# A change to a kernel

A Trainium2 kernel in raw Bass. Each change is traced through the code before it is run; then its result is given, and at the end why.

## The inputs

From the reference program:

~~~python
kernel_name = 'mk_decoder_preln_d1_seqx_r8_3f6fa4'
~~~

The reference program's inputs, by name, type and shape:

~~~text
x: float32 [16, 256, 128]
ctx_1024: float32 [16, 64, 128]
L0_attn_Wq: float32 [128, 128]
L0_attn_Wk: float32 [128, 128]
L0_attn_Wv: float32 [128, 128]
L0_attn_Wo: float32 [128, 128]
L0_attn_gamma: float32 [128]
L0_attn_beta: float32 [128]
L0_xattn_Wk: float32 [128, 128]
L0_xattn_Wv: float32 [128, 128]
L0_xattn_bv: float32 [128]
L0_xattn_Wq: float32 [128, 128]
L0_xattn_bq: float32 [128]
L0_xattn_Wo: float32 [128, 128]
L0_xattn_bo: float32 [128]
L0_ffn_Wr: float32 [128, 8]
L0_ffn_br: float32 [8]
L0_ffn_W1: float32 [8, 128, 512]
L0_ffn_b1: float32 [8, 512]
L0_ffn_W2: float32 [8, 512, 128]
L0_ffn_b2: float32 [8, 128]
~~~

## The kernel

This version passes the check below. Parts that the changes do not touch are left out, as marked.

~~~python
import concourse.bass as bass
from concourse import mybir
from contextlib import ExitStack
from typing import NamedTuple
F32 = mybir.dt.float32
F32R = mybir.dt.float32r
BF16 = mybir.dt.bfloat16
ALU = mybir.AluOpType
ACT = mybir.ActivationFunctionType
AX = mybir.AxisListType
P = 128
B, S, E = 16, 256, 128
C = 64
H, D = 16, 8
NE, F = 8, 512
FB = F // P
TOK = 2 * S
NT = TOK // P
NP = B * S // TOK
NG, NJ = 4, 4
ROWS = 4 * D
# ... lines 22 to 26 left out
YB = 3
PG = 3
CHUNKS = NE * FB
# ... lines 30 to 33 left out
class Step(NamedTuple):
    name: str
    n: int
    buf: str
    pe: float = None
    act: float = None
    dve: float = None
    pool: float = None
    sp: float = None
# ... lines 43 to 123 left out
    Step("YT", 0, "m", pe=11.01, dve=10.01, sp=0.5),
]
FIRST = [
# ... lines 127 to 132 stand in the diff
    Step("constants", 0, "-", pool=0.5),
    Step("Q", 0, "u", pe=0.75, act=0.75, dve=0.5),
    Step("xwk", 0, "y", pe=1, act=1.5, dve=0.75),
    Step("K", 0, "m", pe=1.25, act=1.25, dve=1, sp=0.25),
    Step("xwq", 0, "-", dve=1.5),
    Step("cT", 0, "t", pe=1.5, act=1.75, dve=1.25),
    Step("gwo", 0, "u", pe=1.75, dve=2),
# ... lines 140 to 146 stand in the diff
    Step("MAX", 1, "t", pe=3, dve=3),
    Step("w1r", 2, "-", act=3.25, pool=1.5),
    Step("MAX", 2, "s", pe=3.25, dve=3.25),
# ... lines 150 to 159 left out
    Step("MT", 0, "m", pe=5, dve=5.25, sp=0.75),
# ... lines 161 to 172 left out
    Step("MT", 1, "m", pe=8.25, dve=7.5, sp=1),
# ... lines 174 to 176 left out
    Step("w1", 0, "y", pe=9, act=8.25, dve=9.5),
# ... lines 178 to 191 left out
    Step("BT", 1, "u", pe=12, dve=8.75),
    Step("SC", 12, "s", pe=12.25, act=9.5, pool=5.25),
    Step("SC", 13, "t", pe=12.5, act=9.75, pool=5.5),
# ... lines 195 to 201 stand in the diff
    Step("T1", 1, "t", pe=14, act=11.5, dve=9.75),
    Step("SA", 4, "-", dve=14, pool=7),
    Step("BT", 2, "m", pe=14.25, dve=10),
    Step("w2", 0, "-", act=14.5, pool=7.25),
    Step("BT", 3, "v", pe=14.5, dve=10.75),
    Step("TA", 0, "u", pe=14.75, act=11.75, dve=10.25),
    Step("Q", 1, "s", pe=15, act=12, dve=11.25),
    Step("NA", 4, "-", act=15),
    Step("w2", 1, "-", act=15.25, pool=8),
    Step("K", 1, "t", pe=15.25, act=12.25, dve=10.5, sp=2),
    Step("V", 1, "y", pe=15.5, dve=13),
    Step("w2", 2, "-", act=15.5, pool=8.25),
    Step("WO", 0, "u", pe=15.75, dve=11.5),
    Step("w1", 1, "t", pe=16, act=12.5, dve=12),
    Step("w1", 2, "v", pe=16.25, act=12.75, dve=12.25),
    Step("w1", 3, "m", pe=16.5, act=13.25, dve=12.5),
    Step("w1", 4, "s", pe=16.75, act=13.5, dve=12.75),
# ... lines 219 to 223 left out
    Step("w2", 3, "-", act=18, pool=8.5),
# ... lines 225 to 242 left out
    Step("MT", 2, "u", pe=21.75, dve=19, sp=2.25),
    Step("XO", 0, "m", pe=22, dve=18.25),
    Step("XO", 1, "y", pe=22.25, dve=18.75),
    Step("w1", 5, "s", pe=22.5, act=17.25, dve=19.5),
    Step("w1", 6, "v", pe=22.75, act=17.5, dve=19.75),
    Step("w1", 7, "y", pe=23, act=17.75, dve=20),
# ... lines 249 to 253 left out
    Step("MT", 3, "v", pe=24.5, dve=21.25, sp=2.5),
    Step("SC", 16, "s", pe=24.75, act=19.25, pool=8.75),
    Step("SC", 17, "t", pe=25, act=19.5, pool=9),
# ... lines 257 to 264 stand in the diff
BY_HI = ("xwk", "xwv", "xwo", "wr", "cT", "kp", "vp", "ka", "vo", "w1")
FILL = {("BT", 2): 1, ("BT", 3): 1, ("K", 0): 2, ("MAX", 0): 3, ("MAX", 7): 4, ("MAX", 8): 1, ("MAX", 20): 1, ("MAX", 21): 2, ("MAX", 22): 2, ("MT", 1): 2, ("MT", 2): 1, ("MT", 3): 1, ("PT", 0): 1, ("Q", 0): 1, ("SC", 0): 2, ("SC", 1): 1, ("SC", 2): 2, ("SC", 17): 5, ("SC", 18): 3, ("SC", 19): 1, ("T1", 0): 1, ("T2", 0): 1, ("T3", 0): 1, ("TA", 0): 1, ("TA", 1): 2, ("V", 0): 1, ("bias", 0): 2, ("cT", 0): 1, ("gwo", 0): 3, ("ka", 0): 1, ("kp", 0): 5, ("w1", 5): 2, ("w1", 6): 2, ("xwk", 0): 1, ("xwo", 0): 2}
PER = {"T1": 1, "Q": 1, "K": 1, "V": 1, "MAX": 12, "MT": 2, "SC": 16}
BUFFERS = "stmuvy"
NO_BUFFER = "-"
class Phase:
    KINDS = [("W", "A", "Z"), ("X", "A", "Z"), ("X", "A", "Z", "G"), ("X", "A", "G"), ("X", "G"), ("G",)]
    LOOP, ROUNDS = 2, NP - 3
    def __init__(self, kind, g=None, f=None, a=None, z=None):
# ... lines 274 to 276 left out
        self.before = {b: sum(self.count(k, b) * (self.ROUNDS if k == self.LOOP else 1) for k in range(kind))
                       for b in BUFFERS}
# ... lines 279 to 283 left out
        self.first = kind == 0
        self.last = kind == 4
# ... lines 286 to 300 left out
    def find(self, name, n=0):
        return next(s for s in self.all if s[0:2] == (name, n))
    def z_pair(self, name, n):
        return n // PER[name] if self.first else self.z
# ... lines 305 to 322 left out
def bass_decoder_layer(nc, x, ctx_in, wq, wk, wv, wo, gamma, beta, xwk, xwv, xbv, xwq, xbq, xwo, xbo,
                       wr, br, w1, b1, w2, b2, out):
    x_v = x.rearrange("b (t p) e -> p (b t) e", p=P)
# ... lines 326 to 328 left out
    with ctx:
# ... lines 330 to 333 left out
        def sem(name):
            return ctx.enter_context(nc.semaphore(name))
# ... lines 336 to 355 left out
        w2_hi = sb("w2_hi", [P, CHUNKS, E], F32R)
        w2_lo = sb("w2_lo", [P, CHUNKS, E], F32R)
        ka_hi = sb("ka_hi", [P, NP * P], F32R)
        ka_lo = sb("ka_lo", [P, NP * P], F32R)
        vo_hi = sb("vo_hi", [P, NP, E], F32R)
        vo_lo = sb("vo_lo", [P, NP, E], F32R)
        x_t = sb("x_t", [P, NT, E])
        x_r = sb("x_r", [P, NT, E])
# ... lines 364 to 369 left out
        ln = sb("ln", [P, NT, E])
        tT_hi = sb("tT_hi", [P, TOK], F32R)
        tT_lo = sb("tT_lo", [P, TOK], F32R)
        qk = sb("qk", [P, 4, TOK], F32R)
# ... lines 374 to 379 stand in the diff
        prob = sb("prob", [P, PG, NJ, 3 * P])
        attT = sb("attT", [P, 2, 2, S])
        rden = sb("rden", [P, NT, H])
        att = ln
        x1 = sb("x1", [P, NT, E])
# ... lines 385 to 393 left out
        sums = sb("sums", [P, 2, NT, E])
# ... lines 395 to 398 left out
        xT_hi, xT_lo = ({n: w[:, k * P:(k + 1) * P] for k, n in enumerate(("xwk", "xwv", "xwo"))}
# ... lines 400 to 404 left out
        y_sb = sb("y_sb", [P, YB, TOK])
        br_row = x1[0:1, 2, E // 2:E // 2 + NE]
        acc = sb("acc", [P, TOK])
        cell_rows = acc[0:ROWS, :].rearrange("p (a s) -> p a s", a=2)
        gate_b = sb("gate_b", [P, NE, TOK])
        stage = gate_b
        c_in = prob[:, 0, :, :].rearrange("p j t -> p (j t)")[:, 0:NP * E].rearrange("p (n e) -> p n e", e=E)
        b1_pairs = w2_lo[:, CHUNKS - 8:CHUNKS, :].rearrange("p c e -> p (c e)")
        xbo_pair, centre_r, share_r, ones_r = (w2_hi[:, CHUNKS - 4 + k, :] for k in range(4))
        whole = prob[:, 1, :, :].rearrange("p j t -> p (j t)")[:, 0:2 * F + E]
# ... lines 415 to 433 left out
        sbuf_s = ps("sbuf_s", [P, NJ, TOK])
        sbuf_m = ps("sbuf_m", [P, TOK])
        h_ps = ps("h_ps", [P, 2, TOK])
        y_ps = ps("y_ps", [P, TOK])
        ps_of = {"s": sbuf_s[:, 0, :], "t": sbuf_s[:, 2, :], "m": sbuf_m[:, :],
# ... lines 439 to 458 stand in the diff
        set_free = sem("set_free")
        table_hi = sem("table_hi")
        w2_hi_made = sem("w2_hi_made")
# ... lines 462 to 468 left out
        free = {b: sem(f"free_{b}") for b in BUFFERS}
# ... lines 470 to 473 left out
        hi_made = {k: sem(f"hi_made_{k}") for k in "zab"}
        stacked = sem("stacked")
        nm_stacked = [sem(f"nm_stacked_{b}") for b in range(2)]
        nm_cleared = sem("nm_cleared")
        cells_made = sem("cells_made")
        cells_loaded = sem("cells_loaded")
# ... lines 480 to 498 left out
        block = ctx.enter_context(nc.Block())
        def filled(eng, ph, step):
            eng.wait_ge(full[step.buf], ph.fill(step) + 1)
# ... lines 502 to 507 stand in the diff
            return prob[:, n % 16 // 2 % PG, 2 * (n % 2):2 * (n % 2) + 2, :]
        def blocks(ap, first):
            b = ap.rearrange("p (c t) -> p c t", t=P)
            return b[:, 0:3:2, :] if first else b[:, 1, :]
# ... lines 512 to 517 left out
        def as_w2(ap):
            return ap.rearrange("p n f -> p (n f)").rearrange("p (c d) -> p c d", d=E)
        SPLIT = {"T1": ("z", 0, 3), "Q": ("z", 1, 3), "K": ("z", 2, 3),
                 "TA": ("a", 0, 4), "T2": ("a", 1, 4), "PT": ("a", 2, 4), "T3": ("a", 3, 4)}
        SPLIT_BUF = {"T1": (tT_hi, tT_lo), "Q": (q_hi, q_lo), "K": (k_hi, k_lo), "TA": (tT_hi, tT_lo),
# ... lines 523 to 529 left out
        CELL_DMAS = 8
        Y_USER = [max(k for k in range(-NE, e) if (k % NE) % YB == e % YB) for e in range(NE)]
        SQUARE = {"wo": 3, "xwk": 4, "xwv": 5, "xwo": 6}
        def hi_wait(eng, ph, s):
            k, at, n = SPLIT[s.name]
            pair = ph.z_pair(s.name, s.n) if k == "z" else ph.a
            eng.wait_ge(hi_made[k if k == "z" else ph.chain(s.n)], pair * n + at + 1)
        def z_rows(ph, n):
            return (uT_hi, uT_lo) if ph.first and n else (tT_hi[:, :], tT_lo[:, :])
        def split_bufs(ph, s):
            return z_rows(ph, s.n) if s.name == "T1" else [v[:, :] for v in SPLIT_BUF[s.name]]
        def split_words(ph, s):
            if s.name not in SPLIT_HALVES:
                return slice(0, TOK)
            ks = ph.tiles(s.n)
            return slice(ks[0] * P, (ks[-1] + 1) * P)
        @block.sync
        def _(sp):
            def row(v):
                return v.rearrange("(a e) -> a e", a=1)
            sp.dma_start(x_t[:, :, :], x_v[:, 0:NT, :]).then_inc(x_loaded, 16)
            for n, w in enumerate([wq, wk, wv]):
                sp.dma_start(w_in[:, n, :], w).then_inc(wq_loaded, 16)
            for n, v in enumerate([gamma, beta, xbv, xbq]):
                sp.dma_start(vec_rows[n:n + 1, :], row(v)).then_inc(wq_loaded, 16)
            for n, w in enumerate([wo, xwk, xwv, xwo, xwq]):
                sp.dma_start(w_in[:, 3 + n, :], w).then_inc(w_loaded, 16)
            sp.dma_start(bias_rows[:, :], b2).then_inc(w_loaded, 16)
# ... lines 558 to 579 stand in the diff
                    for a, dst in enumerate((qs, ks)):
                        sp.dma_start(words(dst[r, :, :]).rearrange("p g (b s) -> p (g b) s", s=S),
                                     cell_rows[11:ROWS:4, a, :].unsqueeze(1).to_broadcast([6, 2 * NG, S]))\
                          .then_inc(cells_loaded, 16)
            def spread_gates(ph):
                drained(sp, ph, "GT")
                sp.sem_inc(sp_turn, 1)
                if ph.g is not None:
# ... lines 588 to 591 left out
            def step(ph, s):
                name, n = s[0:2]
                if name == "K":
# ... lines 595 to 608 stand in the diff
                    if ph.parts == ("G",):
                        for h, b in enumerate(LAST_BANKS):
                            sp.wait_ge(free[b], ph.before[b] + 1)
                            sp.dma_start(out_v[:, ph.g * NT + 2 * h:ph.g * NT + 2 * h + 2, :], kept[:, 2 * h:2 * h + 2, :])\
                              .then_inc(stored, 16)
                    else:
# ... lines 615 to 640 stand in the diff
            pool.memset(ident[:, :], 0.0).then_inc(ident_made, 1)
            pool.wait_ge(ident_made, 1)
            pool.affine_select(out=ident[:, :], in_=ident[:, :], compare_op=ALU.not_equal, fill=1.0, base=0,
# ... lines 644 to 652 left out
            pool.affine_select(out=causal[:, :, :], in_=causal[:, :, :], compare_op=ALU.is_ge, fill=MASKED,
                               base=0, pattern=[[0, NG], [-1, P]], channel_multiplier=1).then_inc(filler_made, 1)
            steps_done = [0]
            def mark(ins):
                steps_done[0] += 1
                ins.then_inc(pool_step, 1)
            def settle():
                pool.wait_ge(pool_step, steps_done[0])
            def constants():
# ... lines 662 to 665 left out
                pool.affine_select(out=centre, in_=centre, compare_op=ALU.not_equal, fill=1.0 - 1.0 / P,
                                   base=0, pattern=[[-1, P]], channel_multiplier=1).then_inc(base_made, 1)
                pool.wait_ge(base_made, 3)
# ... lines 669 to 674 stand in the diff
                pool.memset(v_t[:, :, :, :], 0.0).then_inc(mask_base, 1)
                pool.wait_ge(mask_base, 6)
                pool.memset(v_t[:, :, :, D:D + 1], 1.0).then_inc(const_made, 1)
                pool.memset(cp[:, :, :], 0.0).then_inc(const_made, 1)
                pool.memset(zeros[:, :, :], 0.0).then_inc(const_made, 1)
            def cells():
# ... lines 681 to 693 left out
            def mask(ph, s):
                drained(pool, ph, "SC", s.n)
# ... lines 696 to 699 left out
            def inverse_deviation(k, at, ks, on):
                w = slice(ks[0], ks[-1] + 1)
# ... lines 702 to 715 left out
            count, first, second = power[:, 0, :], power[:, 1, :], power[:, 2, :]
# ... lines 717 to 754 left out
            def weigh(ph, e):
# ... lines 756 to 758 left out
                if e == 0:
                    if ph.g is None:
                        pool.wait_ge(cells_loaded, 16 * CELL_DMAS)
                    if ph.g is not None:
                        filled(pool, ph, ph.find("YT"))
                    pool.tensor_tensor(acc[:, :], y, gate_b[:, e, :], ALU.mult).then_inc(summed, 1)
                else:
                    mark(pool.tensor_tensor(y, y, gate_b[:, e, :], ALU.mult))
                    settle()
                    pool.wait_ge(summed, ph.f * NE + e)
                    pool.tensor_tensor(acc[:, :], acc[:, :], y, ALU.add).then_inc(summed, 1)
            def step(ph, s):
# ... lines 771 to 785 left out
                if name == "w1r":
                    c = slice(2 * n, 2 * n + 2)
                    pool.wait_ge(w1_hi_made, n + 1)
                    pool.tensor_tensor(w1_lo[:, c, :], stage[:, c, :], w1_hi[:, c, :], ALU.subtract).then_inc(w1_lo_made, 1)
                if name == "w2":
                    c = slice(8 * n, 8 * n + 8)
# ... lines 792 to 797 stand in the diff
                    constants()
                if name == "cells":
                    cells()
            def body(ph):
# ... lines 802 to 804 left out
                settle()
# ... lines 806 to 810 left out
        def _(pe):
# ... lines 812 to 817 left out
            for n in range(3):
                pe.transpose(sbuf_s[:, n, 0:P], w_in[:, n, :], ident[:, :])
            pe.transpose(sbuf_s[:, 3, 0:4], vec_rows[:, :], ident[0:4, 0:4]).then_inc(set_full, 1)
            pe.wait_ge(filler_made, 2)
            pe.wait_ge(set_free, 1)
            def transposes(dst, src, ks=range(NT)):
                for k in ks:
                    last = pe.transpose(dst[:, k * P:(k + 1) * P], src[:, k, :], ident[:, :])
                return last
# ... lines 827 to 829 left out
            def project_wide(buf, t_hi, t_lo, w, ks=range(NT)):
                for k in ks:
                    t = slice(k * P, (k + 1) * P)
# ... lines 833 to 836 left out
            def project_rows(dst, t_hi, t_lo, w_hi, w_lo, ks=range(NT)):
                for k in ks:
                    w = slice(k * P, (k + 1) * P)
# ... lines 840 to 843 left out
            def heads_of(ph, n):
                return range(NJ) if ph.f is not None else range(2 * (n % 2), 2 * (n % 2) + 2)
            def max_scores(ph, m):
                pair, n = ph.z_pair("MAX", m), m % 12
                b, kind = divmod(n // 2, 3)
                tile = 2 * b + (kind > 0)
                js = heads_of(ph, n)
# ... lines 851 to 867 stand in the diff
                        rows = slice(CELL * c, CELL * (c + 1))
                        for j in js:
                            t = slice(CELL * j, CELL * (j + 1))
                            diagonal = sbuf_s[rows, j, :].rearrange("p (g s) -> p g s", s=width)
                            last = pe.matmul(diagonal[:, :, width - P + CELL * c:width - P + CELL * (c + 1)],
# ... lines 873 to 877 left out
                for j in js:
                    diagonal = sbuf_s[:, j, :].rearrange("p (g s) -> p g s", s=width)[:, :, width - P:width]
                    last = pe.matmul(diagonal, ident_bf[:, :], causal[:, 0:len(gs), :],
                                     start=False, stop=True, skip_group_check=True)
                return last
            def scores(ph, n):
# ... lines 884 to 897 stand in the diff
            def values(ph, n, dst):
                b, u = divmod(n, 2)
                for v in range(2):
                    pe.wait_ge(prob_made, ph.a * 16 + 4 * n + 2 * v + 2)
                    for first in (True, False):
                        tile = v_t[:, 2 * b + (not first), :, :].rearrange("p h w -> p (h w)")
                        for j in range(NJ):
                            o = dst[VW * j:VW * (j + 1), :]
                            c = ((2 * u * NJ) + 2 * j + v) * VW - v * VW // 2
                            last = pe.matmul(o[:, 0:S] if first else o[:, P:S], tile[:, c:c + VW],
                                             blocks(prob[:, (2 * n + v) % PG, j, :], first),
                                             start=first and v == 0, stop=True, skip_group_check=not (first and v == 0))
                return last
            def step(ph, s):
                name, n, buf = s[0:3]
                quad = name in ("MAX", "SC") and ph.f is not None
# ... lines 914 to 916 left out
                if not (isinstance(before, int) and before == 0):
                    pe.wait_ge(free[buf], before)
                dst = ps_of[buf]
                if ph.f is None:
                    for _ in range(FILL.get((name, n), 0)):
# ... lines 922 to 928 stand in the diff
                if name in ("Q", "K"):
                    drained(pe, ph, "T1", n)
                    w = "QK".index(name)
                    last = three(dst, wT_hi[:, w, :], wT_lo[:, w, :], *z_rows(ph, n))
                if name == "V":
                    drained(pe, ph, "T1", n)
                    if ph.first:
# ... lines 936 to 938 left out
                if quad:
                    odd = ph.find(name, n + 1)
                    behind = ph.fill(odd)
                    if not (isinstance(behind, int) and behind == 0):
                        pe.wait_ge(free["t"], behind)
# ... lines 944 to 946 left out
                if name == "MT":
                    drained(pe, ph, "MAX", 6 * n + 4)
                    drained(pe, ph, "MAX", 6 * n + 5)
# ... lines 950 to 955 stand in the diff
                    if ph.find("PV", 2 * b).buf != ph.find("PV", 2 * b + 1).buf:
                        drained(pe, ph, "PV", 2 * b)
                    drained(pe, ph, "PV", 2 * b + 1)
                    for u in range(2):
                        last = pe.transpose(dst[:, u * P:(u + 1) * P], attT[:, b, u, k * P:(k + 1) * P], ident[:, :])
                if name == "WO":
                    drained(pe, ph, "TA", n)
                    if ph.f is None:
                        drained(pe, ph, "gwo")
                    if ph.first:
# ... lines 966 to 968 left out
                if name == "XS":
                    drained(pe, ph, "T2", n)
                    if ph.f is None:
                        drained(pe, ph, "ka")
                    for k in ph.tiles(n):
                        w = slice(k * P, (k + 1) * P)
                        c = bass.ds(ph.a * P + (k // 2) * C, C)
                        o = dst[:, k * C:(k + 1) * C]
                        last = three(o, tT_hi[:, w], tT_lo[:, w], ka_hi[:, c], ka_lo[:, c])
                if name == "PT":
                    drained(pe, ph, "XS", n)
                    last = transposes(dst, cp, ph.tiles(n))
                if name == "XO":
                    drained(pe, ph, "PT", n)
                    if ph.f is None:
                        drained(pe, ph, "vo")
                    for k in ph.tiles(n):
                        w = slice(k * P, (k + 1) * P)
                        v = bass.ds(ph.a, 1)
# ... lines 988 to 998 left out
                if name == "YT" and ph.parts == ("G",):
                    for h, b in enumerate(LAST_BANKS):
                        pe.wait_ge(free[b], ph.before[b])
# ... lines 1002 to 1018 left out
                if name == "gwo":
                    drained(pe, ph, "wo")
# ... lines 1021 to 1024 left out
                if name == "w1":
                    pe.wait_ge(w1_lo_made, n // 2 + 1)
# ... lines 1027 to 1035 left out
                if name in ("kp", "vp"):
                    w = "xw" + name[0]
                    drained(pe, ph, w)
                    drained(pe, ph, "cT", n)
                    last = three(dst, xT_hi[w], xT_lo[w], cT_hi, cT_lo)
                if name == "ka":
                    drained(pe, ph, "kp", n)
                    pe.wait_ge(xwq_made, 1)
                    last = three(dst, xwq_hi[:, :], xwq_lo[:, :], kp_hi, kp_lo)
                if name == "vo":
                    drained(pe, ph, "xwo")
                    drained(pe, ph, "vp", n)
# ... lines 1048 to 1054 left out
            def first_product(ph, c):
                e, fb = divmod(c, FB)
                if c == 0:
                    pe.wait_ge(free["m"], ph.before["m"])
                    for b in "uvy":
                        pe.wait_ge(free[b], ph.before[b])
# ... lines 1061 to 1065 left out
            def second_product(ph, c):
                e, fb = divmod(c, FB)
                if ph.last and c == CHUNKS - 1:
# ... lines 1069 to 1072 left out
                    pe.matmul(y_ps[:, :], w2_hi[:, c, :], h_lo[:, c % HB, :], start=False, stop=True).then_inc(second_done, 1)
# ... lines 1074 to 1091 left out
        def _(act):
# ... lines 1093 to 1098 left out
            act.activation(vec[:, :], sbuf_s[:, 3, 0:4], ACT.Copy).then_inc(set_hi, 1)
            def table(ph, s):
                name, n, buf = s[0:3]
                filled(act, ph, s)
                src = ps_of[buf]
                half = slice(n * TOK, (n + 1) * TOK)
                if name == "wo":
                    act.activation(woT, src[:, 0:P], ACT.Copy).then_inc(free[buf], 1)
# ... lines 1107 to 1109 left out
                if name == "bias":
                    act.activation(biasT[:, :], src[:, 0:NE], ACT.Copy).then_inc(free[buf], 1)
# ... lines 1112 to 1114 left out
                if name == "w1":
# ... lines 1116 to 1122 left out
                if name == "vo":
                    ins = act.activation(vo_hi[:, n * NT:(n + 1) * NT, :], src.rearrange("p (n e) -> p n e", e=E), ACT.Copy)
                ins.then_inc(table_hi, 1)
            def normalise(k, at, out, src, ks, on):
                act.wait_ge(rstd_made[on], at + 1)
                for n in ks:
                    ins = act.activation(out[:, n, :], src[:, n, :], ACT.Identity,
                                         bias=drop[k][:, n:n + 1], scale=rstd[k][:, n:n + 1])
                ins.then_inc(normed[on], 1)
            def step(ph, s):
                name, n, buf = s[0:3]
                if name in TABLES:
# ... lines 1135 to 1155 stand in the diff
                    filled(act, ph, s)
                    if ph.g is not None:
                        for k in range(NE // 2):
                            act.wait_ge(g_spread[k], ph.f * 32)
                    act.activation(gT[:, :], ps_of[buf], ACT.Copy).then_inc(free[buf], 1)
                if name in SPLIT:
                    filled(act, ph, s)
                    if name == "Q" and not (ph.first and n == 0):
                        act.wait_ge(stacked, ph.z_pair(name, n) * 16 * STACK_DMAS)
# ... lines 1165 to 1170 left out
                    ins.then_inc(hi_made[SPLIT[name][0] if SPLIT[name][0] == "z" else ph.chain(n)], 1)
                if name == "SC":
                    filled(act, ph, s)
                    if n >= 2 * PG:
                        filled(act, ph, ph.find("PV", 3 if n >= 16 else (n // 2 - PG) // 2))
                    if ph.first and n == 2:
                        act.wait_ge(pairs_made, 1)
                    act.activation(pair_of_heads(n), halves[buf][:, :, 0:3 * P], ACT.Exp).then_inc(free[buf], 1)
                if name == "PV":
                    filled(act, ph, s)
                    act.activation(attT[:, n // 2, n % 2, :], ps_of[buf][:, 0:S], ACT.Copy).then_inc(free[buf], 1)
                if name == "XS":
# ... lines 1183 to 1187 left out
                    last.then_inc(free[buf], 1)
# ... lines 1189 to 1214 left out
        def _(dve):
            steps_done = [0]
            def mark(ins):
                steps_done[0] += 1
                ins.then_inc(dve_step, 1)
            def settle():
                dve.wait_ge(dve_step, steps_done[0])
            dve.sem_inc(stored, 16)
            def setup():
# ... lines 1224 to 1228 left out
                dve.tensor_tensor(wT_lo[:, 2, :].rearrange("p (h d) -> p h d", d=D),
                                  sbuf_s[:, 2, 0:P].rearrange("p (d h) -> p h d", h=H),
                                  wT_hi[:, 2, :].rearrange("p (h d) -> p h d", d=D), ALU.subtract).then_inc(set_free, 1)
                dve.tensor_scalar(lift[:, :], vec[:, 1:2], vec[:, 0:1], 1.0 / P, ALU.subtract, ALU.mult).then_inc(lift_made, 1)
            def level_xwq():
# ... lines 1234 to 1241 left out
                dve.tensor_tensor(xwq_lo[:, :], w_in[:, 7, :], xwq_hi[:, :], ALU.subtract).then_inc(xwq_made, 1)
            def table(ph, s):
# ... lines 1244 to 1246 left out
                if name == "gwo":
# ... lines 1248 to 1253 left out
                    dve.tensor_tensor(wT_lo[:, 3, :], gwo, wT_hi[:, 3, :], ALU.subtract).then_inc(free[buf], 1)
# ... lines 1255 to 1257 left out
                if name in xT_hi:
                    ins = dve.tensor_tensor(xT_lo[name], src[:, 0:P], xT_hi[name], ALU.subtract)
                if name == "wr":
                    ins = dve.scalar_tensor_tensor(out=wr_lo, in0=src[:, 0:NE], scalar=0.5, in1=wr_hi,
                                                   op0=ALU.mult, op1=ALU.subtract)
                if name == "w1":
                    ins = dve.tensor_tensor(w1_lo[:, n, :], src, w1_hi[:, n, :], ALU.subtract)
                if name == "cT":
                    ins = dve.tensor_tensor(cT_lo, src, cT_hi, ALU.subtract)
                if name == "kp":
                    ins = dve.tensor_tensor(kp_lo, src, kp_hi, ALU.subtract)
                if name == "vp":
                    ins = dve.scalar_tensor_tensor(out=vp_lo, in0=src, scalar=vec[:, 2:3], in1=vp_hi,
                                                   op0=ALU.add, op1=ALU.subtract)
                if name == "ka":
                    ins = dve.scalar_tensor_tensor(out=ka_lo[:, half], in0=src, scalar=C_SCALE,
                                                   in1=ka_hi[:, half], op0=ALU.mult, op1=ALU.subtract)
                if name == "vo":
                    ins = dve.tensor_tensor(vo_lo[:, n * NT:(n + 1) * NT, :], src.rearrange("p (n e) -> p n e", e=E),
                                            vo_hi[:, n * NT:(n + 1) * NT, :], ALU.subtract)
                ins.then_inc(free[buf], 1)
            def statistics(k, src, ks, on):
                for n in ks:
                    mark(dve.bn_stats(st6[k][:, n, :], src[:, n, :]))
                settle()
                for n in ks:
                    dve.bn_aggr(mv[k][:, n, :], st6[k][:, n, :]).then_inc(var_made[on], NT // len(ks))
            def step(ph, s):
# ... lines 1286 to 1291 left out
                if name == "pairs":
                    dve.wait_ge(ident_made, 2)
                    mark(dve.tensor_reduce(odd[:, :], ident[:, 1:P:32], AX.X, ALU.add, negate=True))
                    settle()
                    dve.wait_ge(pairs_hi, 2)
                    for v, w in ((b1_pairs, whole[:, 0:2 * F]), (xbo_pair, whole[:, 2 * F:2 * F + E])):
# ... lines 1298 to 1305 stand in the diff
                    h = n // 3
                    drained(dve, ph, *(("BT", 2 * h + 1 if ph.first else 3), ("WO", h), ("XO", h))[n % 3])
                    statistics("a", (att, x1, x2)[n % 3], ph.tiles(h), ph.chain(h))
                if name in SPLIT:
                    w = split_words(ph, s)
                    hi, lo = (v[:, w] for v in split_bufs(ph, s))
                    hi_wait(dve, ph, s)
                    if name in SPLIT_PLUS:
                        ins = dve.scalar_tensor_tensor(out=lo, in0=src[:, w], scalar=1.0, in1=hi,
                                                       op0=ALU.add, op1=ALU.subtract)
                    elif name in SPLIT_SCALE:
                        ins = dve.scalar_tensor_tensor(out=lo, in0=src[:, w], scalar=SPLIT_SCALE[name], in1=hi,
                                                       op0=ALU.mult, op1=ALU.subtract)
                    else:
                        ins = dve.tensor_tensor(lo, src[:, w], hi, ALU.subtract)
                    ins.then_inc(free[buf], 1)
                if name == "PT":
                    drained(dve, ph, "XS", n)
                    ks = ph.tiles(n)
                    mark(dve.reciprocal(crec[:, ks[0]:ks[-1] + 1], csum[:, ks[0]:ks[-1] + 1]))
                if name == "V":
                    filled(dve, ph, s)
                    if ph.first and n == 0:
                        dve.wait_ge(const_made, 5)
                    if ph.first:
                        dve.tensor_copy(v_t[:, :, :, 0:D], src.rearrange("p (k h d) -> p k h d", h=H, d=D))\
                           .then_inc(free[buf], 1)
# ... lines 1333 to 1336 left out
                    ins.then_inc(free[buf], 1)
                if name == "MAX":
                    filled(dve, ph, s)
                    b, kind = divmod(n % 12 // 2, 3)
                    tile = 2 * b + (kind > 0)
                    gs = slice(0, NG) if kind == 0 else slice(2 * kind - 2, 2 * kind)
                    j = 2 * (n % 2)
                    dve.tensor_reduce(negmax[:, tile, :].rearrange("p (j g) -> p j g", g=NG)[:, j:j + 2, gs],
                                      halves[buf].rearrange("p j (g s) -> p j g s", g=NG if kind == 0 else 2),
                                      AX.X, ALU.max, negate=True).then_inc(free[buf], 1)
# ... lines 1347 to 1355 stand in the diff
                    mark(dve.reciprocal(rden[:, n, :], v[:, :, D]))
                    settle()
                    dve.tensor_tensor(att[:, n, :].rearrange("p (h d) -> p h d", d=D), v[:, :, 0:D],
                                      rden[:, n, :].unsqueeze(2).to_broadcast([P, H, D]), ALU.mult).then_inc(free[buf], 1)
                if name == "WO":
                    filled(dve, ph, s)
                    dve.wait_ge(xr_loaded, ph.a * 16 + 16)
                    ks = slice(ph.tiles(n)[0], ph.tiles(n)[-1] + 1)
                    if ph.first:
                        dve.tensor_tensor(x1[:, ks, :], x_r[:, ks, :], src.rearrange("p (k e) -> p k e", e=E)[:, ks, :],
                                          ALU.add).then_inc(free[buf], 1)
                        return
                    mark(dve.tensor_tensor(x1[:, ks, :], x_r[:, ks, :], side_by_side(buf)[:, ks, 1, :], ALU.add))
                    settle()
                    dve.tensor_tensor(x1[:, ks, :], x1[:, ks, :], side_by_side(buf)[:, ks, 0, :],
                                      ALU.add).then_inc(free[buf], 1)
                if name == "XS":
                    filled(dve, ph, s)
                    ks = slice(ph.tiles(n)[0], ph.tiles(n)[-1] + 1)
                    dve.tensor_reduce(cmax[:, ks], src[:, 0:NT * C].rearrange("p (k c) -> p k c", c=C)[:, ks, :], AX.X,
                                      ALU.max, negate=True).then_inc(cmax_made[ph.chain(n)], 1)
                if name == "XO":
                    settle()
                    filled(dve, ph, s)
                    if ph.f is not None:
                        dve.wait_ge(kept_made, ph.f + 1)
                    for k in ph.tiles(n):
                        ins = dve.scalar_tensor_tensor(out=x2[:, k, :], in0=src[:, k * E:(k + 1) * E],
                                                       scalar=crec[:, k:k + 1], in1=x1[:, k, :],
                                                       op0=ALU.mult, op1=ALU.add)
                    ins.then_inc(free[buf], 1)
                if name == "LG":
                    filled(dve, ph, s)
# ... lines 1389 to 1393 left out
                    dve.tensor_tensor(xs[:, :, :], v[:, :, 0, :], below[:, :, :], ALU.add).then_inc(free[buf], 1)
                    drained(dve, ph, "LG")
# ... lines 1396 to 1414 left out
                if name == "YT":
                    filled(dve, ph, s)
                    dve.wait_ge(kept_made, ph.g + 1)
                    dve.tensor_tensor(kept, kept, src.rearrange("p (k e) -> p k e", e=E), ALU.add).then_inc(free[buf], 1)
            def last_pair(ph):
# ... lines 1420 to 1431 left out
                for h, b in enumerate(LAST_BANKS):
                    ks = slice(2 * h, 2 * h + 2)
                    dve.wait_ge(full[b], ph.before[b] + 1)
                    dve.tensor_tensor(kept[:, ks, :], kept[:, ks, :],
                                      ps_of[b].rearrange("p (k e) -> p k e", e=E)[:, ks, :], ALU.add).then_inc(free[b], 1)
# ... lines 1437 to 1448 left out
            def hidden_lo(ph, c):
                dve.wait_ge(hhi_made, ph.f * CHUNKS + c + 1)
                dve.scalar_tensor_tensor(out=h_lo[:, c % HB, :], in0=h_ps[:, c % 2, :], scalar=0.0,
                                         in1=h_hi[:, c % HB, :], op0=ALU.max, op1=ALU.subtract).then_inc(hlo_made, 1)
# ... lines 1453 to 1483 left out
~~~

## The check

Each version is built for the chip and then run in the instruction-level simulator with its race detector on. The run must end, and the outputs must be finite and agree with the reference within bounds. A version can fail by a data race, a semaphore race, a deadlock, NaN or inf, wrong values, a read of memory that it has not written, or a refusal by the build. The simulator fills memory that was never written with NaN and refuses most reads of bytes that still belong to an earlier tile.

## Change 1, to the kernel above

~~~diff
--- before.py
+++ after.py
@@ -127,6 +127,7 @@
     Step("SZ", 0, "-", dve=0, pool=0),
     Step("NZ", 0, "-", act=0),
     Step("T1", 0, "t", pe=0, act=0.25, dve=0.25),
+    Step("stacks", 0, "-", pool=0.2),
     Step("masks", 0, "-", pool=0.25),
     Step("wo", 0, "s", pe=0.25, act=0.5),
     Step("bias", 0, "v", pe=0.5, act=1),
@@ -140,7 +141,7 @@
     Step("xwv", 0, "m", pe=2, act=2.25, dve=1.75),
     Step("kp", 0, "v", pe=2.25, act=2, dve=2.5),
     Step("V", 0, "y", pe=2.5, dve=2.25),
-    Step("cells", 0, "-", pool=2.75),
+    Step("cells", 0, "-", pool=2.75, sp=1.6),
     Step("w1r", 0, "-", act=2.75, pool=1),
     Step("MAX", 0, "s", pe=2.75, dve=2.75),
     Step("w1r", 1, "-", act=3, pool=1.25),
@@ -195,7 +196,7 @@
     Step("PV", 2, "m", pe=12.75, act=10.75),
     Step("NA", 3, "-", act=13),
     Step("SC", 14, "s", pe=13, act=10, pool=5.75),
-    Step("SC", 15, "t", pe=13.25, act=10.25, pool=6, sp=1.5),
+    Step("SC", 15, "t", pe=13.25, act=10.25, pool=6),
     Step("kp", 1, "v", pe=13.5, act=10.5, dve=9.25),
     Step("PV", 3, "u", pe=13.75, act=11),
     Step("NA", 1, "-", act=13.75),
@@ -257,8 +258,15 @@
     Step("SC", 18, "s", pe=25.25, act=19.75, pool=9.25),
     Step("SC", 19, "t", pe=25.5, act=20, pool=9.5),
     Step("XL", 1, "-", sp=0),
+    Step("bL", 0, "-", sp=0.3),
     Step("w1L", 0, "-", sp=0.5),
+    Step("w1L", 1, "-", sp=0.51),
+    Step("w1L", 2, "-", sp=0.52),
+    Step("w1L", 3, "-", sp=0.53),
     Step("w2L", 0, "-", sp=1.25),
+    Step("w2L", 1, "-", sp=1.26),
+    Step("w2L", 2, "-", sp=1.27),
+    Step("w2L", 3, "-", sp=1.28),
     Step("RL", 0, "-", sp=1.75),
 ]
 TABLES = ("wo", "gwo", "xwk", "xwv", "xwo", "bias", "wr", "cT", "kp", "vp", "ka", "vo", "w1")
@@ -374,6 +382,8 @@
         q_hi, q_lo, k_hi, k_lo = (qk[:, n, :] for n in range(4))
         stacks = sb("stacks", [P, 2, NG, TOK], F32R)
         qs, ks = stacks[:, 0], stacks[:, 1]
+        qs0, ks0 = (w[:, 0:16, :].rearrange("p (g c) e -> p g (c e)", g=NG) for w in (w2_hi, w2_lo))
+        nm0_hi, nm0_lo = (w[0:H, 16:20, :].rearrange("p c e -> p (c e)") for w in (w2_hi, w2_lo))
         v_t = sb("v_t", [P, NT, H, VW])
         negmax = sb("negmax", [P, NT, H])
         nm_hi, nm_lo = q_hi[0:H, :], q_lo[0:H, :]
@@ -439,20 +449,22 @@
                  "u": h_ps[:, 0, :], "v": h_ps[:, 1, :], "y": y_ps[:, :]}
         halves = {"s": sbuf_s[:, 0:2, :], "t": sbuf_s[:, 2:4, :]}
         x_loaded = sem("x_loaded")
+        x1_loaded = sem("x1_loaded")
         xr_loaded = sem("xr_loaded")
         wq_loaded = sem("wq_loaded")
         w_loaded = sem("w_loaded")
         c_loaded = sem("c_loaded")
-        w1_loaded = sem("w1_loaded")
+        w1_loaded = [sem(f"w1_loaded_{k}") for k in range(NE // 2)]
         b_loaded = sem("b_loaded")
         pairs_hi = sem("pairs_hi")
         pairs_made = sem("pairs_made")
         w1_hi_made = sem("w1_hi_made")
         w1_lo_made = sem("w1_lo_made")
-        w2_loaded = sem("w2_loaded")
+        w2_loaded = [sem(f"w2_loaded_{k}") for k in range(NE // 2)]
         ident_made = sem("ident_made")
         mask_base = sem("mask_base")
         const_made = sem("const_made")
+        const0_made = sem("const0_made")
         filler_made = sem("filler_made")
         set_full = sem("set_full")
         set_hi = sem("set_hi")
@@ -502,6 +514,12 @@
         def drained(eng, ph, name, n=0):
             step = ph.find(name, n)
             eng.wait_ge(free[step.buf], ph.fill(step) + 1)
+        def stacks_of(pair):
+            return (qs0, ks0) if isinstance(pair, int) and pair == 0 else (qs, ks)
+        def maxima_rows(ph, n):
+            return (nm0_hi, nm0_lo) if ph.first and n < 2 else (nm_hi, nm_lo)
+        def x_of(n):
+            return y_sb[:, YB - 1, :].rearrange("p (k e) -> p k e", e=E) if n else x_t[:, :, :]
         def words(ap):
             return ap.bitcast(F32)
         def pair_of_heads(n):
@@ -558,22 +576,26 @@
             sp.dma_start(wr_in[:, :], wr).then_inc(w_loaded, 16)
             sp.dma_start(br_row, row(br)).then_inc(w_loaded, 16)
             sp.dma_start(c_in[:, :, :], ctx_v).then_inc(c_loaded, 16)
-            sp.wait_ge(const_made, 5)
             def stack_rows(ph, n):
+                q_rows, k_rows = stacks_of(ph.z_pair("Q", n))
+                if ph.first:
+                    sp.wait_ge(const_made if n else const0_made, 5 if n else 2)
                 drained(sp, ph, "Q", n)
                 for r, src in enumerate((q_hi, q_lo, q_hi)):
-                    sp.dma_start(words(qs[r:P:4, :, :]), words(src)).then_inc(stacked, 16)
+                    sp.dma_start(words(q_rows[r:P:4, :, :]), words(src)).then_inc(stacked, 16)
                 sp.sem_inc(sp_turn, 1)
                 drained(sp, ph, "K", n)
                 for r, src in enumerate((k_hi, k_hi, k_lo)):
-                    sp.dma_start(words(ks[r:P:4, :, :]), words(src)).then_inc(stacked, 16)
+                    sp.dma_start(words(k_rows[r:P:4, :, :]), words(src)).then_inc(stacked, 16)
             def nm_rows(ph, n):
                 drained(sp, ph, "MT", n)
                 b = n % 2
                 t = slice(b * S, (b + 1) * S)
-                for r, src in enumerate((nm_hi, nm_lo)):
-                    sp.dma_start(words(qs[3 + 4 * r:P:ROWS, :, t]), words(src[:, t])).then_inc(nm_stacked[b], 16)
+                q_rows = stacks_of(ph.z_pair("MT", n))[0]
+                for r, src in enumerate(maxima_rows(ph, n)):
+                    sp.dma_start(words(q_rows[3 + 4 * r:P:ROWS, :, t]), words(src[:, t])).then_inc(nm_stacked[b], 16)
             def spread_cells():
+                sp.wait_ge(const_made, 5)
                 sp.wait_ge(cells_made, 5)
                 for j in range(NJ):
                     r = slice(ROWS * j + 11, ROWS * (j + 1), 4)
@@ -595,14 +617,14 @@
                     stack_rows(ph, n)
                 if name == "MT":
                     nm_rows(ph, n)
+                if name == "cells":
+                    spread_cells()
                 if (name, n) == ("SC", 15):
                     filled(sp, ph, s)
                     for r in range(2):
                         sp.dma_start(words(qs[3 + 4 * r:P:ROWS, :, :]).rearrange("p g (a b) -> p (g a) b", b=P),
                                      zeros[:, :, :].to_broadcast([NJ, NG * NT, P]))\
                           .then_inc(nm_cleared, 16)
-                    if ph.first:
-                        spread_cells()
                 if name == "GT":
                     spread_gates(ph)
                 if name == "YT":
@@ -615,26 +637,32 @@
                         drained(sp, ph, name, n)
                         sp.dma_start(out_v[:, bass.ts(ph.g, NT), :], kept).then_inc(stored, 16)
                 if name == "XL":
-                    sp.wait_ge(hi_made["z"], (ph.z + n) * 3 - 2)
-                    sp.dma_start(x_t[:, :, :], x_v[:, bass.ts(ph.z + n, NT), :]).then_inc(x_loaded, 16)
+                    if not ph.first:
+                        sp.wait_ge(hi_made["z"], (ph.z + n) * 3 - 2)
+                    sp.dma_start(x_of(n), x_v[:, bass.ts(ph.z + n, NT), :])\
+                      .then_inc(x1_loaded if n else x_loaded, 16)
                 if name == "RL":
                     if ph.f is not None:
                         sp.wait_ge(var_made["a"], (ph.a * 3 - 1) * NT)
                     sp.dma_start(x_r[:, :, :], x_v[:, bass.ts(ph.a, NT), :]).then_inc(xr_loaded, 16)
                 if name == "w1L":
-                    sp.dma_start(stage[:, :, :], w1.rearrange("n d f -> d n f")).then_inc(w1_loaded, 16)
+                    c = slice(2 * n, 2 * n + 2)
+                    sp.dma_start(stage[:, c, :], w1.rearrange("n d f -> d n f")[:, c, :]).then_inc(w1_loaded[n], 16)
+                if name == "bL":
                     sp.dma_start(whole[:, 2 * F:2 * F + E], row(xbo).to_broadcast([P, E])).then_inc(b_loaded, 16)
                     sp.dma_start(whole[:, 0:2 * F], b1.rearrange("(a n) f -> a (n f)", n=2).unsqueeze(1)
                                  .to_broadcast([NE // 2, 32, 2 * F])).then_inc(b_loaded, 16)
                 if name == "w2L":
-                    sp.wait_ge(w1_lo_made, NE // 2)
-                    sp.dma_start(as_w2(stage[:, :, :]), w2.rearrange("n (c p) d -> p (n c) d", p=P)).then_inc(w2_loaded, 16)
+                    c = slice(8 * n, 8 * n + 8)
+                    sp.wait_ge(w1_lo_made, n + 1)
+                    sp.dma_start(as_w2(stage[:, :, :])[:, c, :], w2.rearrange("n (c p) d -> p (n c) d", p=P)[:, c, :])\
+                      .then_inc(w2_loaded[n], 16)
             def body(ph):
                 for t in range(SLOTS):
                     for s in ph.steps("sp", t):
                         step(ph, s)
             run_phases(sp, body)
-            sp.wait_ge(nm_cleared, 32 * NP)
+            sp.wait_ge(nm_cleared, 32 * NP - 32)
             sp.wait_ge(stored, 16 * NP + 32)
         @block.gpsimd
         def _(pool):
@@ -669,6 +697,9 @@
                 pool.tensor_copy(centre_r, centre).then_inc(base_made, 1)
                 pool.tensor_copy(share_r, share).then_inc(base_made, 1)
                 pool.tensor_copy(ones_r, ones).then_inc(base_made, 1)
+            def first_stacks():
+                pool.memset(words(qs0), 0.0).then_inc(const0_made, 1)
+                pool.memset(words(ks0), 1.0).then_inc(const0_made, 1)
             def masks():
                 pool.memset(words(qs[:, :, :]), 0.0).then_inc(const_made, 1)
                 pool.memset(words(ks[:, :, :]), 1.0).then_inc(const_made, 1)
@@ -792,6 +823,8 @@
                     pool.wait_ge(w2_hi_made, n + 1)
                     pool.tensor_tensor(w2_lo[:, c, :], as_w2(stage[:, :, :])[:, c, :], w2_hi[:, c, :],
                                        ALU.subtract).then_inc(w2_lo_made, 1)
+                if name == "stacks":
+                    first_stacks()
                 if name == "masks":
                     masks()
                 if name == "constants":
@@ -851,17 +884,19 @@
                 if n == 0:
                     pe.wait_ge(stacked, (pair + 1) * 16 * STACK_DMAS)
                     if ph.first and pair == 0:
+                        pe.wait_ge(const0_made, 2)
+                    elif ph.first:
                         pe.wait_ge(const_made, 5)
+                        pe.wait_ge(cells_loaded, 16 * CELL_DMAS)
                     else:
-                        pe.wait_ge(nm_cleared, pair * 32)
-                    if ph.first and pair == 1:
-                        pe.wait_ge(cells_loaded, 16 * CELL_DMAS)
+                        pe.wait_ge(nm_cleared, pair * 32 - 32)
+                q_rows, k_rows = stacks_of(pair)
                 gs, width = (range(NG), P) if kind == 0 else (range(2 * kind - 2, 2 * kind), S)
                 for at, g in enumerate(gs):
                     for j in js:
                         r = slice(ROWS * j, ROWS * (j + 1))
                         pe.matmul(sbuf_s[:, j, at * width:(at + 1) * width],
-                                  qs[r, g, tile * P:(tile + 1) * P], ks[r, g, b * S:b * S + width],
+                                  q_rows[r, g, tile * P:(tile + 1) * P], k_rows[r, g, b * S:b * S + width],
                                   start=(at == 0), stop=True, skip_group_check=(at > 0))
                 if ph.f is not None:
                     for c in range(NJ):
@@ -884,14 +919,15 @@
                 pair, n = ph.sc_pair(n), n % 16
                 js = heads_of(ph, n)
                 b, g = divmod(n // 2, NG)
+                q_rows, k_rows = stacks_of(pair)
                 if n % 8 == 0:
                     pe.wait_ge(nm_stacked[b], pair * 32 + 32)
                 for first in (True, False):
                     for j in js:
                         r = slice(ROWS * j, ROWS * (j + 1))
                         k0, q0, w = (0, 0, S) if first else (P, P, P)
-                        last = pe.matmul(blocks(sbuf_s[:, j, 0:3 * P], first), ks[r, g, b * S + k0:b * S + k0 + P],
-                                         qs[r, g, b * S + q0:b * S + q0 + w], start=True, stop=True)
+                        last = pe.matmul(blocks(sbuf_s[:, j, 0:3 * P], first), k_rows[r, g, b * S + k0:b * S + k0 + P],
+                                         q_rows[r, g, b * S + q0:b * S + q0 + w], start=True, stop=True)
                         if not first and j == 1 and len(js) == NJ:
                             last.then_inc(full["s"], 1)
                 return last
@@ -922,7 +958,7 @@
                         keep_clock(dst)
                 if name == "T1":
                     pe.wait_ge(normed["z"], ph.z_pair(name, n) + 1)
-                    last = transposes(dst, x_t)
+                    last = transposes(dst, x_of(n))
                 if name in ("TA", "T2", "T3"):
                     pe.wait_ge(normed[ph.chain(n)], ph.a * 3 + ("TA", "T2", "T3").index(name) + 1)
                     last = transposes(dst, ln, ph.tiles(n))
@@ -950,6 +986,8 @@
                     for k in range(2 * (n % 2), 2 * (n % 2) + 2):
                         last = pe.transpose(dst[0:H, k * P:(k + 1) * P], negmax[:, k, :], ident[:, :])
                 if name == "PV":
+                    if ph.first and n == 0:
+                        drained(pe, ph, "V")
                     last = values(ph, n, dst)
                 if name == "BT":
                     b, k = divmod(n, 2)
@@ -1135,21 +1173,24 @@
                     table(ph, s)
                 if name == "w2":
                     c = slice(8 * n, 8 * n + 8)
-                    act.wait_ge(w2_loaded, 16)
+                    act.wait_ge(w2_loaded[n], 16)
+                    if n < 3:
+                        filled(act, ph, ph.find("SC", 14))
+                        filled(act, ph, ph.find("SC", 15))
                     if n == 3:
                         drained(act, ph, "w1", NE - 1)
                         drained(act, ph, "vo", 1)
                     act.activation(w2_hi[:, c, :], as_w2(stage[:, :, :])[:, c, :], ACT.Copy).then_inc(w2_hi_made, 1)
                 if name == "w1r":
                     c = slice(2 * n, 2 * n + 2)
-                    act.wait_ge(w1_loaded, 16)
+                    act.wait_ge(w1_loaded[n], 16)
                     act.activation(w1_hi[:, c, :], stage[:, c, :], ACT.Copy).then_inc(w1_hi_made, 1)
                 if name == "pairs":
                     act.wait_ge(b_loaded, 32)
                     act.activation(b1_pairs, whole[:, 0:2 * F], ACT.Copy).then_inc(pairs_hi, 1)
                     act.activation(xbo_pair, whole[:, 2 * F:2 * F + E], ACT.Copy).then_inc(pairs_hi, 1)
                 if name == "NZ":
-                    normalise("z", ph.z + n, x_t, x_t, range(NT), "z")
+                    normalise("z", ph.z + n, x_of(n), x_of(n), range(NT), "z")
                 if name == "NA":
                     normalise("a", ph.a * 3 + n % 3, ln, (att, x1, x2)[n % 3], ph.tiles(n // 3), ph.chain(n // 3))
                 if name == "GT":
@@ -1298,8 +1339,8 @@
                         ins = dve.scalar_tensor_tensor(out=v, in0=v, scalar=odd[:, 0:1], in1=w, op0=ALU.mult, op1=ALU.add)
                     ins.then_inc(pairs_made, 1)
                 if name == "SZ":
-                    dve.wait_ge(x_loaded, (ph.z + n) * 16 + 16)
-                    statistics("z", x_t, range(NT), "z")
+                    dve.wait_ge(x1_loaded if n else x_loaded, ph.z * 16 if ph.f is not None else 16)
+                    statistics("z", x_of(n), range(NT), "z")
                     if ph.first and n == 0:
                         setup()
                 if name == "SA":
@@ -1347,9 +1388,10 @@
                 if name == "MT":
                     filled(dve, ph, s)
                     w = slice(n % 2 * S, (n % 2 + 1) * S)
-                    mark(dve.tensor_copy(nm_hi[:, w], src[0:H, w]))
-                    settle()
-                    dve.tensor_tensor(nm_lo[:, w], src[0:H, w], nm_hi[:, w], ALU.subtract).then_inc(free[buf], 1)
+                    hi, lo = maxima_rows(ph, n)
+                    mark(dve.tensor_copy(hi[:, w], src[0:H, w]))
+                    settle()
+                    dve.tensor_tensor(lo[:, w], src[0:H, w], hi[:, w], ALU.subtract).then_inc(free[buf], 1)
                 if name == "BT":
                     filled(dve, ph, s)
                     v = src[:, 0:S].rearrange("p (h w) -> p h w", w=VW // 2)
~~~

### Trace

1. Hunks in order.
- Steps: "stacks" on pool at 0.2; "cells" gains sp=1.6; SC 15 loses sp in FIRST; bL added; w1L and w2L become four each.
- Views: `qs0`, `ks0` over chunks 0..15 of `w2_hi`, `w2_lo`; `nm0_hi`, `nm0_lo` over chunks 16..19, rows 0..15.
- Semaphores: `x1_loaded`, `const0_made`, and lists of four for `w1_loaded`, `w2_loaded`.
- Helpers: `stacks_of`, `maxima_rows`, `x_of` (pair 1's x in `y_sb[:, 2]`).
- sync: stacking, maxima, cells, XL, w1L, bL, w2L, final `nm_cleared` count.
- pool: `first_stacks`.
- PE: waits in `max_scores`, operands in MAX and SC, T1 source, a V wait before PV 0.
- ACT: w2 and w1r waits, NZ source. DVE: SZ wait and source, MT destination.

2. Shapes. `"p (g c) e -> p g (c e)"` on 16 chunks with g=4 gives c=4 and 4·128 = 512 = TOK, the shape of `qs`. The maxima view is 4·128 = 512 columns on H=16 rows, like `q_hi[0:H, :]`. `b1_pairs` holds `w2_lo` chunks 24..31, and `xbo_pair, centre_r, share_r, ones_r` hold `w2_hi` 28..31. These are disjoint from 0..19. Both tensors are F32R, as `stacks` is, so the matmul operand types do not change. No SBUF is added.

3. Initial bytes of pair 0. Pool writes 0.0 to `qs0` and 1.0 to `ks0`, each incrementing `const0_made`. SP waits for 2 before its stack DMAs, so the six DMAs to rows r, r+4, ... for r=0..2 follow the memsets. Rows 3 mod 4 stay 0 in q and 1 in k. PE waits `stacked` 96 and `const0_made` 2 before MAX 0. Every byte read is written. The maxima go to rows 3+32i and 7+32i by `nm_rows(0)` and `nm_rows(1)`, and SC waits `nm_stacked[b]` 32.

4. Can pair 1's increments of `stacked` meet PE's wait for 96? The stack DMAs for n=1 need Q 1 drained. Q 1 comes at pe=15, long after MAX 0 in PE's stream, and ACT's Q 1 also waits `stacked` at 96. So no seventh increment can arrive early.

5. Reuse of the borrowed chunks. ACT's w2 n writes chunks 8n..8n+7: n=0,1 hit `qs0`, n=2 hits `nm0_hi`. Before it come `filled(act, ph, ph.find("SC", 14))` and the same for 15. SC 15 is pair 0's last reader, and the PSUM page of the Trainium skill says matmuls start and complete in program order, so all MAX and SC reads of pair 0 are over. `nm0` is read by DVE's subtract and by the DMAs; SC 0 and SC 8 waited for those DMAs. Pool's write of `w2_lo` waits `w2_hi_made` n+1, which carries the same order to `ks0` and `nm0_lo`. n=3 covers 24..31, outside the borrowed part.

6. Pair 1 and the clear. Pair 1 is the first user of `qs`, `ks`. Rows 3 and 7 are zero from `masks()`, and `elif ph.first:` waits `const_made` 5 and `cells_loaded` 128. The clears happen at SC 15 for pairs 1..7. Pair 2 asks `2*32 - 32 = 32`, the clear for pair 1; pair 7 asks 192. The total is 7·32 = 224 = 32·8−32, the final wait. Pair 0 never needs clearing since `qs0` is abandoned.

7. Cells moved earlier. `spread_cells` writes rows 11, 15, ..., 31 of each 32-row group of `qs`, `ks`. Pair 0 does not read these now. Stack DMAs write rows 0..2 mod 4 and maxima write rows 3 and 7, so there is no overlap. The new `sp.wait_ge(const_made, 5)` orders the DMAs after the memsets, and `cells_made` 5 guards `acc`. The count stays 4·2 = 8 DMAs.

8. Did other users rely on the removed `const_made` 5 at PE's MAX 0 or at SP's start? `v_t`: DVE's V 0 waits 5, and the new `drained(pe, ph, "V")` hands that to PE before PV 0; XS and PT, with `cp`, follow PV on PE through TA. `zeros` is read by SP only in later phases, after its wait in `spread_cells`. `stack_rows(ph, 1)` waits 5. Closed.

9. SP order in FIRST: XL 1 (0), K 0 (0.25), bL (0.3), w1L (0.5..0.53), MT 0 (0.75), MT 1 (1), w2L (1.25..1.28), cells (1.6), RL (1.75), K 1 (2), MT 2 (2.25), MT 3 (2.5). Can it lock up? K 0 needs pool's "stacks" at 0.2 and Q, K. MT 0 and MT 1 need MAX results, whose PE waits are `stacked` and `const0_made`. w2L needs w1r on pool at 1..2, fed by w1L ahead of it. Cells needs pool at 2.75, before the later masks such as SC 12 at 5.25. K 1 at pe=15.25 needs only earlier things. No cycle shows.

10. Staging split. w1L n writes `stage[:, 2n:2n+2, :]`, words 1024n..1024n+1023. w2L n writes chunks 8n..8n+7 of 128, the same words. Its wait `w1_lo_made` n+1 follows pool's subtract, which followed ACT's copy through `w1_hi_made`. For n=0 the wait is 1; for n=3 it is 4. Each list semaphore gets one DMA and is waited at 16, which matches the DMA page's rule of one semaphore per in-flight slot. bL's `b_loaded` still sums to 32, and SC 2 waits `pairs_made` before overwriting `prob[:, 1]`.

11. Pair 1's x. XL 1 now has no wait and lands in `y_sb[:, 2, :]` (512 = 4·128). `dve.wait_ge(x1_loaded ...)` for n=1 in FIRST is 16. NZ 1 and T1 1 use the same `x_of(1)`. For later pairs with n=0, `x_loaded` has 16 from pair 0, then 32 for pair 2: `ph.z * 16` = 32. For pair 7 it is 112 = 7·16. XL for pair 2 waits `hi_made` 4, which is pair 1's T1, later than pair 0's use of `x_t`. That the later phases use n=0 is in lines left out; n=1 in the last Z phase would name pair 8, which does not exist.

12. Removing the XL wait also removes a path from NZ 0 to SZ 1, which share `rstd["z"]` and `drop["z"]`. SZ 1's line is left out. DVE's T1 0 at 0.25 waits `hi_made`, which follows PE's T1 0, which follows `normed["z"]`. Any SZ 1 later than 0.25 on DVE is therefore ordered after NZ 0, and T1 1 (dve=9.75) makes a late place probable.

13. Could another view share `y_sb[:, 2]` or `w2` chunks 0..23 in FIRST? Lines 400 to 404 and 415 to 433, which define further views, are left out. The old w2 step waited for other tables only at n=3, which suits chunks 0..23 being unused. Use of `y_sb` by Y comes in later phases, after T1 1 on PE. Nothing printed shows a clash.

14. MT. Pair 0 writes `nm0`, rows 0..15, from PSUM by `tensor_copy`, then `settle()`, then the subtract with one PSUM and one SBUF input. This is legal on VectorE. MT 2 and 3 still use `q_hi`, `q_lo`, after PE waited for pair 1's stacking.

15. Weighing. No fault follows from the printed lines. The riskiest new access is ACT's w2 copy over `qs0` and `nm0_hi`, closed by the `filled` waits on SC 14 and SC 15. The remaining doubt is a hidden alias of `y_sb[:, 2]` and SZ 1's position. The forecast is a pass.

Verdict before the run: it passes the check (chance of passing: 80 in 100).

### Result

The version passed the check.

## Why change 1 passed

A near version failed with a semaphore race:

~~~text
SemaphoreRace: SP (I-69) increments semaphore 100:x_loaded from 16 to 32 and is not ordered after DVE (I-5638)'s wait for it >= 16, which can be met by SP (I-52) (incremented it to 16) and also by this update: on hardware the wait may pass after either.
~~~

From that version to this one:

~~~diff
--- before.py
+++ after.py
@@ -450,4 +450,5 @@
         halves = {"s": sbuf_s[:, 0:2, :], "t": sbuf_s[:, 2:4, :]}
         x_loaded = sem("x_loaded")
+        x1_loaded = sem("x1_loaded")
         xr_loaded = sem("xr_loaded")
         wq_loaded = sem("wq_loaded")
@@ -639,5 +640,6 @@
                     if not ph.first:
                         sp.wait_ge(hi_made["z"], (ph.z + n) * 3 - 2)
-                    sp.dma_start(x_of(n), x_v[:, bass.ts(ph.z + n, NT), :]).then_inc(x_loaded, 16)
+                    sp.dma_start(x_of(n), x_v[:, bass.ts(ph.z + n, NT), :])\
+                      .then_inc(x1_loaded if n else x_loaded, 16)
                 if name == "RL":
                     if ph.f is not None:
@@ -1338,5 +1340,5 @@
                     ins.then_inc(pairs_made, 1)
                 if name == "SZ":
-                    dve.wait_ge(x_loaded, (ph.z + n) * 16 + 16)
+                    dve.wait_ge(x1_loaded if n else x_loaded, ph.z * 16 if ph.f is not None else 16)
                     statistics("z", x_of(n), range(NT), "z")
                     if ph.first and n == 0:
~~~

The change removes XL 1's wait in the first phase: `if not ph.first:` now guards `sp.wait_ge(hi_made["z"], (ph.z + n) * 3 - 2)`, which for pair 1 asked for 1, that is, T1 of pair 0. So both x loads can be in flight before DVE's SZ 0 waits. Two lines keep this right: `.then_inc(x1_loaded if n else x_loaded, 16)`, and SZ's choice of the same semaphore.

The near version sent both loads to `x_loaded`. Its message names SP I-52 (to 16), SP I-69 (16 to 32) and DVE I-5638 waiting for 16; from the lines, likely the initial load, XL 1 and SZ 0. The deciding rule is in the message: a wait must not be satisfiable by an update that is ordered neither after it nor after the increments that it counts. The DMA page of the Trainium skill gives the chip's reason: engines finish independently, so a second DMA's increments can fill the count while the first is still landing.

In this version only one 16 can reach `x_loaded` before SZ 0 has passed. Pair 2's load waits for `hi_made` 4, T1 of pair 1. Counts then agree: pair 0 plus pair 2 give 32 = 2·16, and pair 7 asks 7·16 = 112. The original kernel was protected by the removed wait.

The trace in hindsight. The forecast was right. Step 11 decided it: it quoted the wait on `x1_loaded` and recounted 16, 32 and 112, all correct. It did not say that a shared count would let SZ 0 pass on XL 1's increments, so the risk that the near version shows was closed only implicitly; step 15 ranked the w2 copy higher. Step 12 rested on the left-out position of SZ 1, step 13 on left-out views, step 11 partly on the left-out later XL and SZ steps, and step 9 on a w1r step that is not printed. The pass settles, in the simulator, the doubts about an alias of `y_sb[:, 2]` and SZ 1's order; for the chip both are not run.

To carry over. When a change drops the wait that kept a second DMA load behind the consumer of the first, check whether both loads increment one semaphore. If they can be in flight together and a wait counts only the first, give each its own, as here, or keep a wait that holds the second load back, as the original kernel did; with separate semaphores the later wait counts are recounted.
